# A change to a kernel

A Trainium2 kernel in raw Bass. Each change is traced through the code before it is run; then its result is given, and at the end why.

## The inputs

From the reference program:

~~~python
kernel_name = 'mk_gnn_preln_d2_gnn_r8_1e8d78'
~~~

The reference program's inputs, by name, type and shape:

~~~text
x: float32 [3750, 256]
src: int32 [120000]
dst: int32 [120000]
edge_type_8: int32 [120000]
L0_gnn_conv_weights: float32 [8, 4, 256, 64]
L0_gnn_attn_l: float32 [8, 4, 64]
L0_gnn_attn_r: float32 [8, 4, 64]
L0_gnn_h_bias: float32 [256]
L1_gnn_basis: float32 [4, 256, 256]
L1_gnn_comp: float32 [8, 4]
L1_gnn_loop_w: float32 [256, 256]
L1_gnn_h_bias: float32 [256]
L1_gnn_ln_gamma: float32 [256]
L1_gnn_ln_beta: float32 [256]
~~~

## The kernel

This version passes the check below. Parts that the changes do not touch are left out, as marked.

~~~python
from contextlib import ExitStack
import concourse.bass as bass
import numpy as np
from concourse import mybir
N, E, D, NREL, NH, HD = 3750, 120000, 256, 8, 4, 64
NB = 30
TAIL = N - (NB - 1) * 128
PAIRS = (E + NB * 255) // 256
CH = 2 * PAIRS
G = 32
KT = -(-CH // 128)
PAD = KT * 128 - CH
GROUPS = [(PAD, G - PAD)] + [(k, G) for k in range(G, KT * 128, G)]
ER, EC = 125, 960
PARTS = (slice(0, 112), slice(112, ER))
EP = E + 128
ROW0 = D + NH
FAR = 1048576.0
NEG = -1e30
CUT = 1e31
BIG = float(2.0**100)
F32, I32, BF16, FR = mybir.dt.float32, mybir.dt.int32, mybir.dt.bfloat16, mybir.dt.float32r
UPPER = -4096
ND = 5
CUTS = 15
TURN = 22
ALU = mybir.AluOpType
ACT = mybir.ActivationFunctionType
AX = mybir.AxisListType.X
VE, SE = mybir.EngineType.DVE, mybir.EngineType.Activation
def program(nc, x, src, dst, et, w0, al, ar, hb0, basis, comp, loopw, hb1, gam, bet, out):
    tab0 = nc.dram_tensor("tab0", [NB * 128 * NREL, ROW0], F32).ap()
    tab1 = nc.dram_tensor("tab1", [NB * 128 * NREL, D], F32).ap()
    w1d = [nc.dram_tensor(f"w1d{i}", [128, 2, 2304], F32).ap() for i in range(2)]
    sdst = nc.dram_tensor("sdst", [EP, 1], F32).ap()
    skey = nc.dram_tensor("skey", [EP, 1], F32).ap()
    okey = nc.dram_tensor("okey", [E], F32).ap()
    place = nc.dram_tensor("place", [N, 1], F32).ap()
    dlt = nc.dram_tensor("dlt", [KT * 128, 128], BF16).ap()
    typ = nc.dram_tensor("typ", [KT * 128, 128], BF16).ap()
    qd = nc.dram_tensor("qd", [KT * 128, 127], F32).ap()
    maskd = nc.dram_tensor("maskd", [6, KT, 4, 4, G], F32).ap()
    rtot = nc.dram_tensor("rtot", [ER], F32).ap()
    ctx = ExitStack()
    with ctx:
        def sb(name, shape, dt=F32):
            return ctx.enter_context(nc.sbuf_tensor(name, shape, dt))
        def sem(name):
            return ctx.enter_context(nc.semaphore(name))
        def over(name, shape, dt, at):
            return nc.alloc_sbuf_tensor_at(name, shape, dt, offset=at)[tuple(slice(None) for _ in shape)]
        X = sb("X", [128, NB, D])
        acc_at = nc.sbuf_base
        ACC = sb("ACC", [128, NB * ROW0])
        z_at = nc.sbuf_base
        Z = sb("Z", [128, 2 * G * ROW0])
        FE = Z[:, :].rearrange("p (s k f) -> p s k f", s=2, f=ROW0)
        ST = [Z[:, a:a + 2 * NREL * ROW0].rearrange("p (s r f) -> p s r f", s=2, f=ROW0) for a in (0, G * ROW0)]
        z0 = 2 * NREL * ROW0
        W0 = Z[:, z0:z0 + 4096].rearrange("p (c n) -> p c n", c=2)
        BAS = Z[:, z0 + 4096:z0 + 6144].rearrange("p (c b o) -> p c b o", c=2, b=4)
        PRD = Z[:, z0 + 6144:z0 + 8192]
        oh_at = nc.sbuf_base
        OHZ = sb("OHZ", [128, 2 * G * 128])
        OH = OHZ[:, :].rearrange("p (s k d) -> p s k d", s=2, d=128)
        ERB = ACC[:, 6656:6656 + NB * 32]
        DLB = OHZ[:, G * 128:].bitcast(BF16).rearrange("p (s k e) -> p s k e", s=2, e=128)
        ALR = (OHZ[:, 4800:6848], Z[:, z0 + 4096:z0 + 6144])
        DN, SN, TN, KN, JN = (OHZ[0:ER, EC * i:EC * (i + 1)] for i in range(5))
        TK = OHZ[:, 4800:5824].rearrange("p (t e) -> p t e", e=128)
        TL = OHZ[:, 5824:6848].rearrange("p (t e) -> p t e", e=128)
        H = OHZ[:, 6848:7360].rearrange("p (s f) -> p s f", s=2)
        H1 = OHZ[:, 6144:6912].rearrange("p (s f) -> p s f", s=3)
        MR = OHZ[0:48, 7360:7872].rearrange("p (g h k) -> p g h k", g=4, h=4)
# ... lines 75 to 77 left out
        DL = sb("DL", [128, KT * 128], BF16)
        KI = sb("KI", [128, KT * 128], I32)
        TD = sb("TD", [128, KT, 128])
        TY = TD[:, :, :].rearrange("p t e -> p (t e)").bitcast(BF16).rearrange("p (s c) -> p s c", s=2)
        iob = sb("iob", [128, 128])
        IDX = sb("IDX", [128, 130])
        before, ident, after = IDX[:, 0:128], IDX[:, 1:129], IDX[:, 2:130]
# ... lines 85 to 90 left out
        WH = (over("wh0", [128, 2, 2048], FR, acc_at), over("wh1", [128, 2, 2048], FR, z_at + 4 * 4160))
        WX = (over("wx0", [128, 2, 2048], FR, z_at + 4 * z0 + 32768), over("wx1", [128, 2, 2048], FR, z_at))
        WL = (over("wlh", [128, 2, 256], FR, oh_at + 4 * 4608), over("wlx", [128, 2, 256], FR, oh_at + 4 * 5120))
        HX = (over("hx0", [128, 2, 2, 256], FR, acc_at + 16384), over("hx1", [128, 2, 2, 256], FR, z_at + 4 * 12480))
        HXA = over("hxa", [128, 2, ND, 256], FR, dl_at)
        ELB = sb("ELB", [128, ND, 32])
        HM = [t[:, a:a + 512].rearrange("p (s f) -> p s f", s=2) for t, a in ((ACC, 5120), (OHZ, 5632))]
        MT = ACC[:, 5632:7680]
# ... lines 99 to 127 left out
        ERM = sb("ERM", [128, 1024])
        TLB = ERM[:, 0:512].bitcast(BF16).rearrange("p (t e) -> p t e", e=128)
        TYB = ERM[:, 512:1024].bitcast(BF16).rearrange("p (t e) -> p t e", e=128)
        LW = [ERM[:, 512 * i:512 * i + 512].rearrange("p (c o) -> p c o", c=2) for i in range(2)]
        ERG = sb("ERG", [128, G // 2, 96], BF16)
        TI = OHZ[:, 1920:2944].bitcast(I32).rearrange("p (t e) -> p t e", e=128)
# ... lines 134 to 137 left out
        EV = sb("EV", [128, G * 4])
        E2 = sb("E2", [128, G * 4])
        QQ = sb("QQ", [128, 129])
        FW = sb("FW", [128, 128])
        BW = sb("BW", [128, 128])
        MX = sb("MX", [128, 128])
        ZR = sb("ZR", [128, 128])
        EX = sb("EX", [128, 128])
        PK = sb("PK", [128, 2])
        RV = sb("RV", [1, 2, 128])
        MK = sb("MK", [1, 6, 128])
        MA = sb("MA", [128, 6, KT])
        MB = sb("MB", [128, 4, KT])
        MC = sb("MC", [128, 2, KT])
        sf = sb("sf", [1, 128])
        tb = sb("tb", [1, 128])
        CF = sb("CF", [1, 2, 128])
        CC = sb("CC", [128, 2])
# ... lines 156 to 167 left out
        PB = [ctx.enter_context(nc.psum_tensor(f"PB{i}", [128, 512], F32)) for i in range(8)]
# ... lines 169 to 171 left out
        def sort_if_needed(e):
# ... lines 173 to 175 left out
            def hold(s, to):
                e.wait_ge(s, to)
                e.sem_inc(q_1, 1)
            def chain(s, base):
                done = [0]
                def link(ins):
                    ins.then_inc(s, 1)
                    done[0] += 1
                    hold(s, base + done[0])
                return link, done
            def total(link, to):
                w = 64
                while w:
                    link(e.tensor_tensor(tree[:, 0:w], tree[:, 0:w], tree[:, w:2 * w], ALU.add))
                    w //= 2
                link(e.tensor_copy(to, tree[:, 0:1]))
# ... lines 192 to 224 left out
            with e.If(e.value_load(flag[0:1, 0:1], min_val=0, max_val=E) > 0):
# ... lines 226 to 245 left out
                e.wait_ge(q_0, 48)
                e.dma_start(eq[:, 0:ER], rtot.rearrange("(o q) -> o q", o=1).to_broadcast([ER, ER])).then_inc(q_0, 16)
                e.wait_ge(q_0, 64)
                link(e.memset(tree, 0.0))
# ... lines 250 to 263 left out
        s_m, s_w1p, s_er, s_dp, s_nx, s_mt, s_mr = (sem(f"s_{n}") for n in ("m", "w1p", "er", "dp", "nx", "mt", "mr"))
        s_tu, s_sc, s_ty, s_es, s_oh, s_pick, s_eg = (sem(f"s_{n}") for n in ("tu", "sc", "ty", "es", "oh", "pick", "eg"))
        s_e2, s_et, s_pk, s_row, s_rv, s_cf, s_cc = (sem(f"s_{n}") for n in ("e2", "et", "pk", "row", "rv", "cf", "cc"))
        s_z, s_fx, s_mx, s_zr, s_xr, s_wt, s_fm1, s_ff, s_ef = (
            sem(f"s_{n}") for n in ("z", "fx", "mx", "zr", "xr", "wt", "fm1", "ff", "ef"))
        s_sr, s_pair, s_add, s_acc, s_o1, s_ge, s_id, s_ap, s_pl = (
            sem(f"s_{n}") for n in ("sr", "pair", "add", "acc", "o1", "ge", "id", "ap", "pl"))
        s_nmean, s_sq, s_gm, s_first = (sem(f"s_{n}") for n in ("nmean", "sq", "gm", "first"))
# ... lines 272 to 292 left out
        NG = len(GROUPS)
        full = (NB - 1) * 128
        XS = ((0, 2), (2, 6), (6, 14), (14, 22), (22, NB - 1))
        NORMS = [(0, 2), (2, 6)] + [(a, a + 3) for a in range(6, NB, 3)]
        NPAIR = CH // 2
        FIN = 11
        def x_of(k):
            return next((i for i, (a, b) in enumerate(XS) if k < b), len(XS))
        def norm_of(b):
            return next(i for i, (a, c) in enumerate(NORMS) if b < c) + 1
        def hx_of(layer, b, i):
            return HXA[:, i, b, :] if layer == 0 and b < ND else HX[layer][:, i, b % 2, :]
        def product_no(layer, b, j):
            if layer == 0 and b < ND:
                return 4 * b + j + 1 if j < 4 else 4 * ND + b + 1
            return 5 * (NB * layer + b) + j + 1
        def h_of(layer, b):
            return H[:, b % 2, :] if layer == 0 else H1[:, b % 3, :]
        def reuses_hx(layer, b):
            return b > 1 and (layer == 1 or b >= ND + 2)
        def pair_no(g, q):
            return (GROUPS[g][0] - PAD) // 2 + q
        def quarters(g):
            return -(-GROUPS[g][1] // 8)
        def batch_no(g, c):
            return sum(quarters(i) for i in range(g)) + c // 8
        def halves(g):
            return 2 if GROUPS[g][1] > 4 else 1
        def scored(g, half):
            return sum(halves(i) for i in range(g)) + half + 1
        def all_scored(g):
            return scored(g, halves(g) - 1)
        def mask_loads(g):
            return 1 if GROUPS[g][1] == G else 4
        def added_in_turn(g):
            return 0 if GROUPS[g][1] <= 8 else 3 if GROUPS[g][1] <= 16 else 4
        def landed(layer, g, k):
            if layer == 0:
                return d_fe[g % 2][0], sum(16 * GROUPS[i][1] for i in range(g % 2, g + 1, 2))
            before = sum(16 * GROUPS[i][1] for i in range(g % 2, NG, 2)) if k == 0 else 0
            return d_fe[g % 2][k], before + sum(16 * max(0, min(8, GROUPS[i][1] - 8 * k)) for i in range(g % 2, g + 1, 2))
        def alone(b):
            return b % 5 in (0, 2)
        def so_far(b, kind):
            return sum(alone(k) == kind for k in range(b + 1))
        class Order:
            def __init__(self, own):
                self.own, self.count, self.past = own, {}, []
            def of(self, s=None):
                s = s or self.own
                self.count[s.num] = n = self.count.get(s.num, 0) + 1
                self.past = [(s, n), *self.past[:1]]
                return s, 1
            def last(self, k=1):
                return self.past[k - 1]
        def head_rows(n):
            return (lambda t: t.rearrange("p (h k) -> p h k", h=4),
                    lambda t: t.rearrange("p (h k) -> p h k", h=4)[:, :, 0],
                    lambda t: t.rearrange("p (h k) -> p h k", h=4)[:, :, n - 1])
        cgv, g0, m0, fz, fe, fm = (g4[:, i, :] for i in range(6))
        rings = (6, 7, 1, 0), (6, 7, 1, 2, 3, 4)
        def bank(p):
            return PB[rings[0][p % 4] if p < NPAIR else rings[1][(p - NPAIR) % 6]]
        def by_chunk(t):
            return t.rearrange("(t p) -> p t", p=128)
# ... lines 358 to 360 left out
        def _(sp):
            def load_x(i):
                a, b = XS[i]
                sp.dma_start(X[:, a:b, :], x[a * 128:b * 128, :].rearrange("(b p) f -> p b f", p=128)).then_inc(d_x[i], 16)
# ... lines 365 to 369 left out
            for a, t in enumerate((al, ar)):
                sp.dma_start(ALR[a], t.rearrange("(o r) h d -> o (r h d)", o=1).to_broadcast([128, 2048])).then_inc(d_a[a], 16)
            def load_behind(b):
                if b == 0:
# ... lines 374 to 395 left out
            for layer in range(2):
                to = (tab0, tab1)[layer].rearrange("(b p r) f -> b p r f", p=128, r=NREL)
                for b in range(NB):
                    i = NB * layer + b
                    if layer == 0 and b == ND - 1:
                        sp.wait_ge(s_fr, 8)
                        for c in range(2):
                            sp.dma_start(BAS[:, c, :, :], basis.rearrange("b (c p) o -> c p b o", p=128)[c]).then_inc(d_b[c], 16)
                    if layer == 0 and b == ND:
                        sp.wait_ge(s_tl, ND)
                        for k in range(ND):
                            sp.dma_start(to[k][:, :, D:ROW0], ELB[:, k, :].rearrange("p (r h) -> p r h", h=4)).then_inc(d_el, 16)
                    sp.wait_ge(s_ev, 3 * i + 3)
                    sp.wait_ge(s_e0, i + 1)
                    late = layer == 0 and b < ND
                    if not late:
                        sp.wait_ge(s_tl, i + 1)
                    width = D if layer == 1 or late else ROW0
                    sp.dma_start(to[b][:, :, 0:width], ST[layer][:, b % 2, :, 0:width]).then_inc(d_tab[b % 2], 16)
                    if layer == 0:
                        load_behind(b)
                    if layer == 0 and b == ND + 1:
                        sp.wait_ge(s_key, 1)
                        for p in PARTS:
# ... lines 420 to 422 left out
                        for p in PARTS:
                            sp.dma_start(sdst[0:E, 0].rearrange("(p c) -> p c", c=EC)[p, :], JN[p, :]).then_inc(d_key[2], 16)
                    if layer == 0 and b == ND + 2:
                        sp.wait_ge(s_pad, 2)
                        sp.dma_start(skey[E:EP, 0].rearrange("(p c) -> p c", p=1), SN[0:1, 0:128]).then_inc(d_key[3], 16)
                        sp.dma_start(sdst[E:EP, 0].rearrange("(p c) -> p c", p=1), SN[0:1, 128:256]).then_inc(d_key[4], 16)
                    if layer == 0 and b == TURN:
                        sp.wait_ge(s_loc, 2)
                        sp.dma_start(dlt.rearrange("(t p) e -> p t e", p=128), TLB[:, :, :]).then_inc(d_dlt, 16)
# ... lines 432 to 439 left out
                def load_targets(g):
                    k0, n = GROUPS[g]
                    sp.dma_start(DLB[:, g % 2, 0:n, :].rearrange("p k e -> p (k e)"),
                                 dlt[k0:k0 + n, :].rearrange("(o k) e -> o (k e)", o=1).to_broadcast([128, n * 128])
                                 ).then_inc(d_dlb[g % 2], 16)
                def load_types(g):
                    k0, n = GROUPS[g]
                    a = -(-n // 8)
                    sp.dma_start(TY[0:32 * a, g % 2, 0:128 * n // a],
                                 typ[k0:k0 + n, :].rearrange("(a k) e -> a (k e)", a=a).unsqueeze(1).to_broadcast([a, 32, 128 * n // a])
                                 ).then_inc(d_ty[g % 2], 16)
                def load_masks(g):
                    k0, n = GROUPS[g]
                    w = 4 // mask_loads(g)
                    for h in range(0, 4, w):
                        sp.dma_start(MK[:, :, n * h:n * h + n * w],
                                     maskd[:, k0 // 128, k0 % 128 // G, h:h + w, k0 % G:k0 % G + n].rearrange("(o i) h k -> o i (h k)", o=1)).then_inc(d_gm, 16)
                def load_steps(g):
                    k0, n = GROUPS[g]
                    sp.dma_start(QQ[0:4 * n, 1:128],
                                 qd[k0:k0 + n, :].unsqueeze(0).to_broadcast([4, n, 127])).then_inc(d_gq, 16)
                sp.wait_ge(d_dlt, 16)
                sp.wait_ge(s_er, 1)
# ... lines 463 to 484 left out
                sp.wait_ge(d_lws, 32)
                sp.wait_ge(s_pair, pair_no(NG - 2, G // 4))
                sp.dma_start(WX[1].bitcast(F32), w1d[1][:, :, 0:2048]).then_inc(d_wj[1], 16)
                sp.wait_ge(s_pair, pair_no(NG - 1, 0))
                sp.dma_start(WH[1].bitcast(F32), w1d[0][:, :, 0:2048]).then_inc(d_wj[0], 16)
                for i in range(2):
# ... lines 491 to 502 left out
        def _(pool):
# ... lines 504 to 527 left out
            for j in range(4):
                pool.wait_ge(d_w[j], 16)
            pool.dma_start(cmp_[:, :], comp.rearrange("(o r) b -> o (r b)", o=1).to_broadcast([128, 32])).then_inc(d_m[4], 16)
            for i, t in enumerate((hb0, hb1, gam, bet)):
                pool.dma_start(rows[:, i, :], t.rearrange("(o n) -> o n", o=1).to_broadcast([128, D])).then_inc(d_m[i], 16)
            pool.wait_ge(s_zero, 2)
            pool.dma_start(nxi[0:ER - 1, :], dst[EC:E].rearrange("(p c) -> p c", c=EC)[:, 0:1]).then_inc(d_e[2], 16)
# ... lines 535 to 549 left out
            def relation_weights(c, relations):
                for r in relations:
                    w = (PRD, W0[:, 0, :])[c][:, 256 * r:256 * r + 256]
                    pool.tensor_scalar(w, BAS[:, c, 0, :], cmp_[:, 4 * r:4 * r + 1], None, ALU.mult).then_inc(*o.of())
                    for b in range(1, 4):
                        pool.wait_ge(*o.last())
                        pool.tensor_scalar(MT[:, 512:768], BAS[:, c, b, :], cmp_[:, 4 * r + b:4 * r + b + 1],
                                           None, ALU.mult).then_inc(*o.of())
                        pool.wait_ge(*o.last())
                        pool.tensor_tensor(w, w, MT[:, 512:768], ALU.add).then_inc(
                            *o.of(s_w1p if r == NREL - 1 and b == 3 else None))
# ... lines 561 to 573 left out
            def fetch(layer, g, tab, width):
                k0, n = GROUPS[g]
                for k in range(n):
                    if k % 8 == 0 and g >= 2:
                        pool.wait_ge(s_pair, NPAIR * layer + min(pair_no(g - 2, k // 2 + 4), pair_no(g - 1, 0)))
                    at = bass.IndirectOffsetOnAxis(ap=KI[:, k0 + k:k0 + k + 1], axis=0)
                    pool.indirect_dma_start(FE[:, g % 2, k, 0:width], None, tab, at).then_inc(d_fe[g % 2][k // 8 * layer], 16)
# ... lines 581 to 600 left out
        def _(dv):
# ... lines 602 to 613 left out
            dv.wait_ge(*o.last())
            dv.tensor_scalar(pick[:, :], key16[:, :], own[:, 0:1], None, ALU.is_equal).then_inc(*o.of(s_pick))
            def norm_scale(a, b, no):
                dv.wait_ge(*o.last())
                dv.tensor_scalar(ve[:, a:b], mv[:, a:b, 1], 1e-5, None, ALU.add).then_inc(*o.of(s_ve))
                dv.wait_ge(s_sd, no)
                dv.reciprocal(rs[:, a:b], sd[:, a:b]).then_inc(*o.of())
                dv.wait_ge(*o.last())
                dv.scalar_tensor_tensor(nmr[:, a:b], mv[:, a:b, 0], -1.0, rs[:, a:b], ALU.mult,
                                        ALU.mult).then_inc(*o.of(s_nm))
            def first_stats(k):
                dv.wait_ge(d_x[x_of(k)], 16)
                dv.wait_ge(*o.last(2))
                dv.bn_stats(st6[:, k, :], X[:, k, :]).then_inc(*o.of())
                dv.wait_ge(*o.last())
                dv.bn_aggr(mv[:, k, :], st6[:, k, :]).then_inc(*o.of())
            def first_norm(i):
                a, b = NORMS[i]
                for k in range(a, b):
                    first_stats(k)
                norm_scale(a, b, i + 1)
            def split(raw, rest, tmp):
                dv.wait_ge(*o.last())
                dv.tensor_scalar(tmp.bitcast(I32), raw.bitcast(I32), UPPER, None, ALU.bitwise_and).then_inc(*o.of(s_wm))
                dv.wait_ge(*o.last())
                dv.tensor_tensor(rest, raw, tmp, ALU.subtract).then_inc(*o.of(s_wx))
            def flat(t):
                return t.rearrange("p c n -> p (c n)")
# ... lines 642 to 654 left out
            def fold(i):
                a, c, u = i // 4, i // 2 % 2, i % 2
                n, w = slice(1024 * u, 1024 * u + 1024), 32 * a + 16 * u
                dv.wait_ge(s_fm, i + 1)
                dv.wait_ge(*o.last(2))
                dv.tensor_reduce(wel[:, c, w:w + 16], PRD[:, n].rearrange("p (n d) -> p n d", d=HD), AX,
                                 ALU.add).then_inc(*o.of(s_fr))
            def first_columns(layer, b):
                s, i = b % 2, NB * layer + b
                dv.wait_ge(s_mm, product_no(layer, b, 0))
                if b > 1:
                    dv.wait_ge(d_tab[s], 16 * (NB // 2 * layer + b // 2))
                dv.wait_ge(*o.last(2))
                dv.tensor_copy(ST[layer][:, s, 0:2, 0:D], PB[0][:, :].rearrange("p (r f) -> p r f", r=2)).then_inc(*o.of(s_e0))
            def split_weights(c, half):
                raw = (PRD, W0[:, 0, :])[c][:, 1024 * half:1024 * half + 1024]
                up = (W0[:, 1, :], BAS[:, :, :, :].rearrange("p c b o -> p (c b o)"))[c][:, 1024 * half:1024 * half + 1024]
                dv.wait_ge(s_w1p, c + 1)
                dv.tensor_scalar(up.bitcast(I32), raw.bitcast(I32), UPPER, None, ALU.bitwise_and).then_inc(*o.of())
                dv.wait_ge(*o.last())
                dv.tensor_tensor(raw, raw, up, ALU.subtract).then_inc(*o.of(s_ws if half else None))
            def split_loop():
                raw, up = (t.rearrange("p c o -> p (c o)") for t in LW)
                dv.wait_ge(d_lw, 16)
                dv.wait_ge(*o.last(2))
                dv.tensor_scalar(up.bitcast(I32), raw.bitcast(I32), UPPER, None, ALU.bitwise_and).then_inc(*o.of())
                dv.wait_ge(*o.last())
                dv.tensor_tensor(raw, raw, up, ALU.subtract).then_inc(*o.of(s_lw))
            def edge_counts():
# ... lines 684 to 707 left out
                dv.wait_ge(*o.last(2))
                dv.tensor_scalar(SN[0:1, 0:128], iob[0:1, :], 233.0, None, ALU.mult).then_inc(*o.of(s_pad))
                dv.wait_ge(*o.last(2))
                dv.memset(SN[0:1, 128:256], FAR).then_inc(*o.of(s_pad))
# ... lines 712 to 750 left out
                def over_chunks(t):
                    return t[:, :].unsqueeze(1).to_broadcast([128, KT, NB])
# ... lines 753 to 757 left out
                dv.tensor_tensor(t830[:, :, :], over_chunks(io30), bk[:, :].unsqueeze(2).to_broadcast([128, KT, NB]),
                                 ALU.is_equal).then_inc(*o.of())
                dv.wait_ge(*o.last())
                dv.tensor_tensor(t830[:, :, :], t830[:, :, :], over_chunks(bse), ALU.mult).then_inc(*o.of())
# ... lines 762 to 769 left out
                dv.wait_ge(*o.last())
                dv.tensor_scalar(off[:, :], off[:, :], float(E), None, ALU.min).then_inc(*o.of())
                dv.wait_ge(*o.last())
                dv.tensor_copy(offi[:, :], off[:, :]).then_inc(*o.of(s_off))
                dv.wait_ge(*o.last())
                dv.tensor_scalar(lo[:, :], bk[:, :], 128.0, None, ALU.mult).then_inc(*o.of())
                dv.wait_ge(*o.last())
                dv.tensor_scalar(bkc[:, :], bk[:, :], float(NB - 1), None, ALU.min).then_inc(*o.of(s_bkc))
                yield
                dv.wait_ge(s_bt, 1)
# ... lines 780 to 805 left out
            def masks():
# ... lines 807 to 819 left out
                dv.wait_ge(*o.last())
                dv.tensor_tensor(co, df, dp, ALU.is_equal).then_inc(*o.of(s_m))
                dv.wait_ge(*o.last())
                dv.tensor_tensor(dl, df, dl, ALU.is_equal).then_inc(*o.of())
                dv.wait_ge(*o.last())
                dv.tensor_tensor(gr, co, dl, ALU.mult).then_inc(*o.of())
# ... lines 826 to 841 left out
                dv.tensor_copy(MR, PB[5][0:48, 384:512].rearrange("p (g k) -> p g k", g=4).unsqueeze(2)
                               .to_broadcast([48, 4, 4, G])).then_inc(*o.of(s_mr))
            def last_columns(layer, b):
                s, i = b % 2, NB * layer + b
                dv.wait_ge(s_mm, product_no(layer, b, 4))
                dv.wait_ge(*o.last(2))
                if layer == 0:
                    p = PB[4 + (b < ND and b % 2)]
                    to = ELB[:, b, :] if b < ND else ST[0][:, s, :, D:ROW0]
                    el = p[:, 0:32] if b < ND else p[:, 0:32].rearrange("p (r h) -> p r h", h=4)
# ... lines 852 to 858 left out
            def weights(j):
                n = slice(512 * j, 512 * j + 512)
                dv.wait_ge(d_w[j], 16)
                for c in range(2):
                    i = 2 * j + c
                    if j > 1:
                        dv.wait_ge(s_wh, i - 3)
                    split(W0[:, c, n], WX[0][:, c, n], MT[:, 512 * (i % 4):512 * (i % 4) + 512])
# ... lines 867 to 874 left out
            for b in range(NB):
# ... lines 876 to 886 left out
                if b >= ND:
                    last_columns(0, b)
                elif b == ND - 1:
                    for k in range(ND):
                        last_columns(0, k)
                if b == 3:
                    first_norm(2)
                elif b > 3 and b + 5 < NB:
                    first_stats(b + 5)
                if b > 3 and b % 3 == 0 and b + 3 < NB:
                    norm_scale(b + 3, b + 6, 3 + (b - 3) // 3)
                if b >= ND - 1:
# ... lines 899 to 918 left out
            def load_places(g):
                k0, n = GROUPS[g]
                at = nc.values_load_multi_w_load_instructions(
                    b260[k0 // 128:k0 // 128 + 1, k0 % 128 // 2:(k0 % 128 + n) // 2], engines=[VE],
                    min_val=0, max_val=(NB - 1) * ROW0, skip_runtime_bounds_check_because=
                    "the number of the block is clamped to NB - 1 on the chip")[1]
                for i, v in enumerate(at):
                    places[pair_no(g, i)] = v
            def add(i, width, done):
                a = ACC[:, bass.ds(places[i], width)]
                previous = o.last()
                dv.wait_ge(s_pair, done + i + 1)
                dv.tensor_tensor(a, a, bank(done + i)[:, 0:width], ALU.add).wait_op(*previous, "sem-ge").then_inc(*o.of(s_add))
            def types(g):
                n = GROUPS[g][1]
                rows_, w = 32 * -(-n // 8), 64 * min(n, 8)
                dv.wait_ge(d_ty[g % 2], 16 * (g // 2 + 1))
                for i in range(0, 128 * min(n, 8), 512):
                    dv.wait_ge(s_sc, scored(g, i // 512))
                    dv.scalar_tensor_tensor(ERM[0:rows_, i:i + min(512, 2 * w - i)], TY[0:rows_, g % 2, i:i + min(512, 2 * w - i)], own[0:rows_, 1:2],
                                            PB[2 + i // 512][0:rows_, 0:min(512, 2 * w - i)], ALU.is_equal, ALU.mult).then_inc(*o.of(s_ty))
            def onehot0(g, c):
                k0, n = GROUPS[g]
                w = min(8, n - c)
                if g:
                    dv.wait_ge(s_pair, min(pair_no(g - 1, c // 2 + 4), pair_no(g, 0)))
                dv.tensor_tensor(OH[:, 0, c:c + w, :], DL[:, k0 + c:k0 + c + w].unsqueeze(2).to_broadcast([128, w, 128]),
                                 lanes.unsqueeze(1).to_broadcast([128, w, 128]), ALU.is_equal).then_inc(*o.of(s_oh))
            def scale_rows(g, c):
                s, n = g % 2, GROUPS[g][1]
                w = min(8, n - c)
                f = FE[:, s, c:c + w, 0:D].rearrange("p k (h d) -> p k h d", h=4)
                weights = PB[5][:, 256:256 + 4 * n].rearrange("p (h k) -> p k h", h=4)[:, c:c + w, :]
                dv.wait_ge(*o.last(2))
                dv.tensor_tensor(f, f, weights.unsqueeze(3).to_broadcast([128, w, 4, HD]),
                                 ALU.mult).then_inc(*o.of(s_sr))
            def attend(g):
                k0, n = GROUPS[g]
                R, s = 4 * n, g % 2
                hk, first, final = head_rows(n)
                et_, etr = PB[4][0:R, 0:128], PB[4][0:R, 127::-1]
                qf, qb = QQ[0:R, 0:128], QQ[0:R, 128:0:-1]
                ga, gb, mf, mb, co, gr = (MK[:, i, 0:R] for i in range(6))
# ... lines 962 to 987 left out
                L, B = RV[:, 0, 0:R], RV[:, 1, 0:R]
# ... lines 989 to 1035 left out
            def rescale(g):
                at = places[pair_no(g, 0)]
                a = ACC[:, bass.ds(at, D)].rearrange("p (h d) -> p h d", h=4)
                den = ACC[:, bass.ds(dv.snap(at + D, min_val=D, max_val=(NB - 1) * ROW0 + D), 4)]
                dv.wait_ge(*o.last())
                dv.tensor_tensor(a, a, F4[:, :].unsqueeze(2).to_broadcast([128, 4, HD]), ALU.mult).then_inc(*o.of())
                dv.wait_ge(*o.last(2))
                dv.tensor_tensor(den, den, F4[:, :], ALU.mult).then_inc(*o.of())
            lanes, shift, gamma = PB[5][:, 384:512], PB[0][:, 0:256], PB[5][:, 0:256]
            dv.wait_ge(*o.last())
            dv.tensor_copy(lanes, iob[:, :]).then_inc(*o.of())
            dv.wait_ge(*o.last())
            types(0)
            load_places(0)
            onehot0(0, 0)
            for g in range(NG):
                k0, n = GROUPS[g]
                q0 = pair_no(g, 0)
                begun, before = (added_in_turn(g - 1), GROUPS[g - 1][1] // 2) if g else (0, 0)
                steps = attend(g)
                next(steps)
                next(steps)
                for q in range(begun, min(5, before)):
                    add(q0 - before + q, ROW0, 0)
                next(steps)
                for q in range(5, min(8, before)):
                    add(q0 - before + q, ROW0, 0)
                next(steps)
                for q in range(8, min(11, before)):
                    add(q0 - before + q, ROW0, 0)
                next(steps, None)
                scale_rows(g, 0)
                for q in range(11, before):
                    add(q0 - before + q, ROW0, 0)
                if g:
                    rescale(g)
                for c in range(8, n, 8):
                    scale_rows(g, c)
                    if c == 8:
                        for q in range(3):
                            add(q0 + q, ROW0, 0)
                    if c == 16:
                        add(q0 + 3, ROW0, 0)
                if g + 1 < NG:
                    types(g + 1)
                for c in range(8, n, 8):
                    onehot0(g, c)
                if g + 1 < NG:
                    onehot0(g + 1, 0)
                    load_places(g + 1)
            for q in range(added_in_turn(NG - 1), GROUPS[NG - 1][1] // 2):
                add(pair_no(NG - 1, q), ROW0, 0)
            def finish(b):
                s = b % 2
                a = ACC[:, ROW0 * b:ROW0 * b + D].rearrange("p (h d) -> p h d", h=4)
                dv.wait_ge(*o.last())
                dv.tensor_scalar(dn4[:, s, :], ACC[:, ROW0 * b + D:ROW0 * (b + 1)], 1e-30, None, ALU.max).then_inc(*o.of())
                dv.wait_ge(*o.last())
                dv.reciprocal(rc4[:, s, :], dn4[:, s, :]).then_inc(*o.of())
                dv.wait_ge(*o.last())
                dv.tensor_tensor(H0[:, s, :].rearrange("p (h d) -> p h d", h=4), a,
                                 rc4[:, s, :].unsqueeze(2).to_broadcast([128, 4, HD]), ALU.mult).then_inc(*o.of())
                dv.wait_ge(*o.last())
                dv.tensor_tensor(H0[:, s, :], H0[:, s, :], rows[:, 0, :], ALU.add).then_inc(*o.of())
# ... lines 1100 to 1119 left out
            def onehot(g):
                k0, n = GROUPS[g]
                if g >= 2:
                    dv.wait_ge(s_pair, NPAIR + pair_no(g - 1, 0))
                dv.tensor_tensor(OH[:, g % 2, 0:n, :], DL[:, k0:k0 + n].unsqueeze(2).to_broadcast([128, n, 128]),
                                 lanes.unsqueeze(1).to_broadcast([128, n, 128]), ALU.is_equal).then_inc(*o.of(s_o1))
            dv.wait_ge(s_mm, 10 * NB)
            dv.wait_ge(s_hi, 2 * NB)
# ... lines 1128 to 1132 left out
            onehot(1)
            for g in range(NG):
                k0, n = GROUPS[g]
                load_places(g)
# ... lines 1137 to 1140 left out
                for q in range(n // 2):
                    add(pair_no(g, q), D, NPAIR)
                if g + 2 < NG:
                    onehot(g + 2)
            def stats(first):
                for b in range(first, first + 10):
                    dv.wait_ge(s_ge, b + 1)
                    dv.wait_ge(*o.last(2))
                    dv.bn_stats(st6[:, b, :], ACC[:, ROW0 * b:ROW0 * b + D]).then_inc(*o.of())
                    dv.wait_ge(*o.last())
                    dv.bn_aggr(mv[:, b, :], st6[:, b, :]).then_inc(*o.of())
# ... lines 1152 to 1177 left out
        def _(ac):
            o = Order(o_act)
            def root(a, b, no):
                ac.wait_ge(s_ve, no)
                ac.activation(sd[:, a:b], ve[:, a:b], ACT.Sqrt).then_inc(*o.of(s_sd))
            def relu(layer, b):
                s, i = b % 2, NB * layer + b
                ac.wait_ge(s_nm, norm_of(b) if layer == 0 else FIN + b)
                if layer == 0 and b > 1:
                    ac.wait_ge(s_tr, i - 1)
                if layer == 1 and b > 2:
                    ac.wait_ge(s_tl, i - 2)
                ac.activation(h_of(layer, b), X[:, b, :], ACT.Relu, bias=nmr[:, b:b + 1],
                              scale=rs[:, b:b + 1]).then_inc(*o.of(s_h))
            def upper(layer, b):
                s, i = b % 2, NB * layer + b
                ac.wait_ge(s_hm, i + 1)
                if reuses_hx(layer, b):
                    ac.wait_ge(s_mm, product_no(layer, b - 2, 4))
                ac.activation(hx_of(layer, b, 0), HM[layer][:, s, :], ACT.Copy).then_inc(*o.of(s_hi))
            def columns(layer, b, j):
                s, i = b % 2, NB * layer + b
                ac.wait_ge(s_mm, product_no(layer, b, j))
                if b > 1:
                    ac.wait_ge(d_tab[s], 16 * (NB // 2 * layer + b // 2))
                ac.activation(ST[layer][:, s, 2 * j:2 * j + 2, 0:D], PB[j][:, :].rearrange("p (r f) -> p r f", r=2),
                              ACT.Copy).then_inc(*o.of(s_ev))
            root(0, 2, 1)
            for layer in range(2):
# ... lines 1207 to 1239 left out
                def turned(g):
                    d = DLB[:, g % 2, 0:GROUPS[g][1], :].rearrange("p k e -> p (k e)")
                    ac.wait_ge(d_dlb[g % 2], 16 * (g // 2 + 1))
                    ac.activation(d, d, ACT.Abs, bias=kid[:, 0:1], scale=-1.0).then_inc(*o.of())
                    ac.wait_ge(*o.last())
                    ac.activation(d, d, ACT.Relu, bias=ones[:, 0:1], scale=-1.0).then_inc(*o.of(s_tu))
                def stage(g):
                    k0, n = GROUPS[g]
                    at = nc.values_load_multi_w_load_instructions(
                        b32[k0 // 128:k0 // 128 + 1, k0 % 128 // 2:(k0 % 128 + n) // 2], engines=[SE],
                        min_val=0, max_val=(NB - 1) * 32, skip_runtime_bounds_check_because=
                        "the number of the block is clamped to NB - 1 on the chip")[1]
                    if g:
                        ac.wait_ge(s_sc, all_scored(g - 1))
                    for q in range(n // 2):
                        ac.activation(ERG[:, q, :].rearrange("p (i r) -> p i r", i=3), ER3[:, :, bass.ds(at[q], 32)],
                                      ACT.Copy).then_inc(*o.of(s_eg if q == n // 2 - 1 else None))
# ... lines 1257 to 1260 left out
                for g in range(NG):
                    k0, n = GROUPS[g]
                    R = 4 * n
# ... lines 1264 to 1277 left out
            def scaled(first):
                ac.wait_ge(s_nm, FIN + NB + first // 10)
                for b in range(first, first + 10):
                    a = ACC[:, ROW0 * b:ROW0 * b + D]
                    if not alone(b):
                        ac.activation(a, a, ACT.Identity, bias=nmr[:, b:b + 1], scale=rs[:, b:b + 1]).then_inc(*o.of(s_id))
# ... lines 1284 to 1296 left out
        def _(pe):
            def flip(layer, b):
                s, i = b % 2, NB * layer + b
                pe.wait_ge(s_h, i + 1)
                if b > 1:
                    pe.wait_ge(s_lo, i - 1)
                pe.transpose(PB[6 + s][:, 0:128], h_of(layer, b)[:, 0:128], ident[:, :])
                pe.transpose(PB[6 + s][:, 128:256], h_of(layer, b)[:, 128:256], ident[:, :]).then_inc(s_tr, 1)
            def product(layer, b, to, parts):
                for i in range(2):
                    hx = hx_of(layer, b, i)
                    for c in range(2):
                        for u in range(2 - i):
                            last = pe.matmul(to, hx[:, 128 * c:128 * c + 128], parts[u](c),
                                             start=(i == 0 and c == 0 and u == 0), stop=(i == 1 and c == 1))
                last.then_inc(s_mm, 1)
            def columns(layer, b, j):
                i = NB * layer + b
                if b == 0 and layer == 0:
                    pe.wait_ge(s_wh, 2 * j + 2)
                    pe.wait_ge(s_wx, 2 * j + 2)
                if b == 0 and layer == 1 and j == 0:
                    pe.wait_ge(d_wj[0], 16)
                    pe.wait_ge(d_wj[1], 16)
                if j == 0:
                    pe.wait_ge(s_hi, i + 1)
                    pe.wait_ge(s_lo, i + 1)
                if b and j == 0:
                    pe.wait_ge(s_e0, i)
                elif b:
                    pe.wait_ge(s_ev, 3 * (i - 1) + j)
                product(layer, b, PB[j][:, :], [lambda c, w=w: w[:, c, 512 * j:512 * j + 512] for w in (WH[layer], WX[layer])])
            def rest(layer, b):
                i, n = NB * layer + b, 64 if layer == 0 else 256
                if b == 0 and layer == 0:
                    pe.wait_ge(s_wh, 9)
                    pe.wait_ge(s_wx, 9)
                elif b == 0:
                    pe.wait_ge(d_wj[2], 16)
                    pe.wait_ge(d_wj[3], 16)
                else:
                    pe.wait_ge(s_tl, i - (layer == 0 and b < ND))
                product(layer, b, PB[4 + (layer == 0 and b < ND and b % 2)][:, 0:n], [lambda c, w=w: w[:, c, :] for w in ((weh, wex) if layer == 0 else WL)])
            pair = 0
            def weigh(g, q, width, slot):
                nonlocal pair
                if 4 <= pair < NPAIR:
                    pe.wait_ge(s_add, pair - 3)
                if pair >= NPAIR + 6:
                    pe.wait_ge(s_add, pair - 5)
                p = bank(pair)[:, 0:width]
                pe.matmul(p, OH[:, slot, 2 * q, :], FE[:, g % 2, 2 * q, 0:width], start=True, stop=False)
                pe.matmul(p, OH[:, slot, 2 * q + 1, :], FE[:, g % 2, 2 * q + 1, 0:width],
                          start=False, stop=True).then_inc(s_pair, 1)
                pair += 1
            pe.wait_ge(s_const, 1)
            flip(0, 0)
            for b in range(NB):
# ... lines 1355 to 1360 left out
                if b >= ND:
                    rest(0, b)
                elif b == ND - 1:
                    for k in range(ND):
                        rest(0, k)
# ... lines 1366 to 1381 left out
            def scores(g, half):
                k0, n = GROUPS[g]
                if half == 0:
                    pe.wait_ge(s_eg, g + 1)
                    if g == 0:
                        pe.wait_ge(s_ev, 3 * NB)
                        pe.wait_ge(s_tl, NB)
                for m in (2 * half, 2 * half + 1):
                    for a in range(-(-n // 8)):
                        q = 4 * a + m
                        if q >= n // 2:
                            continue
                        for i in range(3):
                            last = pe.matmul(PB[2 + half][32 * a:32 * a + 32, 256 * (m % 2):256 * (m % 2) + 256],
                                             ERG[:, q, 32 * i:32 * i + 32],
                                             DLB[:, g % 2, 2 * q:2 * q + 2, :].rearrange("p k e -> p (k e)"),
                                             start=(i == 0), stop=(i == 2))
                last.then_inc(s_sc, 1)
            def select(g):
                n = GROUPS[g][1]
                parts = -(-n // 8)
                pe.wait_ge(s_ty, all_scored(g))
                if g == 0:
                    pe.wait_ge(s_pick, 1)
                for j in range(min(n, 8)):
                    to = PB[4][:, 128:256].rearrange("p (a k h) -> p a k h", a=4, h=4)[:, 0:parts, j, :]
                    last = pe.matmul(to, ERM[0:32 * parts, 128 * j:128 * j + 128],
                                     pick[0:32 * parts, 0:4 * parts].rearrange("p (a h) -> p a h", h=4), start=True, stop=True)
                last.then_inc(s_es, 1)
            def late(g, a, b):
                for q in range(a, min(b, GROUPS[g][1] // 2)) if g >= 0 else ():
                    if q % 4 == 0:
                        pe.wait_ge(s_oh if q else s_sr, batch_no(g, 2 * q) + 1)
                    weigh(g, q, ROW0, 0)
            pe.wait_ge(s_minus, 1)
            pe.wait_ge(s_const, 2)
            pe.wait_ge(s_m, 1)
            dl, co, no, none = MB[:, 1, :], MA[:, 4, :], MK[0:1, 0, 0:KT], MK[0:1, 1, 0:KT]
            pe.matmul(PB[5][:, 256:256 + KT], before, dl, start=True, stop=False)
            pe.matmul(PB[5][:, 257:256 + KT], MX[:, :], dl[:, 0:KT - 1], start=False, stop=False)
            pe.matmul(PB[5][:, 256:256 + KT], ident[0:1, :], no, start=False, stop=True).then_inc(s_dp, 1)
            pe.wait_ge(s_m, 3)
            pe.matmul(PB[5][:, 264:264 + KT], after, co, start=True, stop=False)
            pe.matmul(PB[5][:, 264:263 + KT], ZR[:, :], co[:, 1:KT], start=False, stop=False)
            pe.matmul(PB[5][:, 264:264 + KT], ident[0:1, :], none, start=False, stop=True).then_inc(s_nx, 1)
            pe.wait_ge(s_m, 4)
            pe.transpose(PB[5][0:48, 384:512], MA[:, :, :].rearrange("p i t -> p (i t)"), ident[:, :]).then_inc(s_mt, 1)
            for half in range(halves(0)):
                scores(0, half)
            select(0)
            pe.wait_ge(s_acc, 1)
            for g in range(NG):
                k0, n = GROUPS[g]
                R = 4 * n
                pe.wait_ge(s_e2, g + 1)
                pe.transpose(PB[4][0:R, 0:128], E2[:, 0:R], ident[:, :]).then_inc(s_et, 1)
                late(g - 1, 4, 5)
                pe.wait_ge(s_pk, g + 1)
                pe.transpose(PB[5][0:1, 0:R], PK[0:R, 0:1], ident[0:R, 0:R])
                pe.transpose(PB[5][0:1, 128:128 + R], PK[0:R, 1:2], ident[0:R, 0:R]).then_inc(s_row, 1)
                late(g - 1, 5, 8)
                pe.wait_ge(s_cf, g + 1)
                pe.matmul(PB[4][0:R, 256:257], CF[:, 0, 0:R], ones[0:1, 0:1], start=True, stop=True)
                pe.matmul(PB[4][0:R, 257:258], CF[:, 1, 0:R], ones[0:1, 0:1], start=True, stop=True).then_inc(s_cc, 1)
                late(g - 1, 8, 11)
                pe.wait_ge(s_xr, g + 1)
                pe.transpose(PB[5][:, 256:256 + R], EX[0:R, :], ident[0:R, 0:R]).then_inc(s_wt, 1)
                if g:
                    pe.wait_ge(s_fm1, g)
                    pe.matmul(PB[4][:, 400:404], OH[0:1, 0, 0, :], fm, start=True, stop=True).then_inc(s_ff, 1)
                late(g - 1, 11, 16)
                if g + 1 < NG:
                    scores(g + 1, 0)
                late(g, 0, 3)
                if g + 1 < NG and halves(g + 1) > 1:
                    scores(g + 1, 1)
                late(g, 3, 4)
                if g + 1 < NG:
                    select(g + 1)
            late(NG - 1, 4, 16)
            pe.wait_ge(s_nm, FIN)
            flip(1, 0)
            for b in range(NB):
                columns(1, b, 0)
                columns(1, b, 1)
                if b + 1 < NB:
# ... lines 1468 to 1470 left out
                rest(1, b)
            for g in range(NG):
                n = GROUPS[g][1]
                pe.wait_ge(s_o1, g + 1)
# ... lines 1475 to 1478 left out
_INS = ['x', 'src', 'dst', 'edge_type_8', 'L0_gnn_conv_weights', 'L0_gnn_attn_l', 'L0_gnn_attn_r', 'L0_gnn_h_bias',
        'L1_gnn_basis', 'L1_gnn_comp', 'L1_gnn_loop_w', 'L1_gnn_h_bias', 'L1_gnn_ln_gamma', 'L1_gnn_ln_beta']
def kernel(**inputs):
# ... lines 1482 to 1485 left out
    for name in _INS:
# ... lines 1487 to 1491 left out
        args.append(nc.dram_tensor(f"in_{name}", a.shape, mybir.dt.from_np(a.dtype), kind="ExternalInput").ap())
    o = nc.dram_tensor("out_0", (N, D), F32, kind="ExternalOutput").ap()
# ... lines 1494 to 1497 left out
~~~

## The check

Each version is built for the chip and then run in the instruction-level simulator with its race detector on. The run must end, and the outputs must be finite and agree with the reference within bounds. A version can fail by a data race, a semaphore race, a deadlock, NaN or inf, wrong values, a read of memory that it has not written, or a refusal by the build. The simulator fills memory that was never written with NaN and refuses most reads of bytes that still belong to an earlier tile.

## Change 1, to the kernel above

~~~diff
--- before.py
+++ after.py
@@ -325,7 +325,9 @@
         def mask_loads(g):
             return 1 if GROUPS[g][1] == G else 4
         def added_in_turn(g):
-            return 0 if GROUPS[g][1] <= 8 else 3 if GROUPS[g][1] <= 16 else 4
+            return 0 if GROUPS[g][1] <= 8 else 9 if g == NG - 1 else 4
+        def cuts(g):
+            return (6, 10, 14) if g == NG - 1 else (5, 8, 11)
         def landed(layer, g, k):
             if layer == 0:
                 return d_fe[g % 2][0], sum(16 * GROUPS[i][1] for i in range(g % 2, g + 1, 2))
@@ -943,7 +945,7 @@
                 if g:
                     dv.wait_ge(s_pair, min(pair_no(g - 1, c // 2 + 4), pair_no(g, 0)))
                 dv.tensor_tensor(OH[:, 0, c:c + w, :], DL[:, k0 + c:k0 + c + w].unsqueeze(2).to_broadcast([128, w, 128]),
-                                 lanes.unsqueeze(1).to_broadcast([128, w, 128]), ALU.is_equal).then_inc(*o.of(s_oh))
+                                 (iob[:, :] if c and g == NG - 1 else lanes).unsqueeze(1).to_broadcast([128, w, 128]), ALU.is_equal).then_inc(*o.of(s_oh))
             def scale_rows(g, c):
                 s, n = g % 2, GROUPS[g][1]
                 w = min(8, n - c)
@@ -1055,30 +1057,35 @@
                 steps = attend(g)
                 next(steps)
                 next(steps)
-                for q in range(begun, min(5, before)):
+                cut = cuts(g)
+                for q in range(begun, min(cut[0], before)):
                     add(q0 - before + q, ROW0, 0)
                 next(steps)
-                for q in range(5, min(8, before)):
+                for q in range(cut[0], min(cut[1], before)):
                     add(q0 - before + q, ROW0, 0)
+                if g == NG - 1:
+                    onehot0(g, 8)
                 next(steps)
-                for q in range(8, min(11, before)):
+                for q in range(cut[1], min(cut[2], before)):
                     add(q0 - before + q, ROW0, 0)
+                if g == NG - 1:
+                    onehot0(g, 16)
                 next(steps, None)
                 scale_rows(g, 0)
-                for q in range(11, before):
+                for q in range(cut[2], before):
                     add(q0 - before + q, ROW0, 0)
                 if g:
                     rescale(g)
                 for c in range(8, n, 8):
                     scale_rows(g, c)
-                    if c == 8:
-                        for q in range(3):
+                    if c == 8 or g == NG - 1:
+                        for q in range(3 * (c // 8 - 1), 3 * (c // 8)):
                             add(q0 + q, ROW0, 0)
-                    if c == 16:
+                    elif c == 16:
                         add(q0 + 3, ROW0, 0)
                 if g + 1 < NG:
                     types(g + 1)
-                for c in range(8, n, 8):
+                for c in range(8 if g + 1 < NG else 24, n, 8):
                     onehot0(g, c)
                 if g + 1 < NG:
                     onehot0(g + 1, 0)
@@ -1412,6 +1419,8 @@
                 for q in range(a, min(b, GROUPS[g][1] // 2)) if g >= 0 else ():
                     if q % 4 == 0:
                         pe.wait_ge(s_oh if q else s_sr, batch_no(g, 2 * q) + 1)
+                        if q and g == NG - 1:
+                            pe.wait_ge(s_sr, batch_no(g, 2 * q) + 1)
                     weigh(g, q, ROW0, 0)
             pe.wait_ge(s_minus, 1)
             pe.wait_ge(s_const, 2)
@@ -1435,21 +1444,21 @@
                 R = 4 * n
                 pe.wait_ge(s_e2, g + 1)
                 pe.transpose(PB[4][0:R, 0:128], E2[:, 0:R], ident[:, :]).then_inc(s_et, 1)
-                late(g - 1, 4, 5)
+                late(g - 1, 4, cuts(g)[0])
                 pe.wait_ge(s_pk, g + 1)
                 pe.transpose(PB[5][0:1, 0:R], PK[0:R, 0:1], ident[0:R, 0:R])
                 pe.transpose(PB[5][0:1, 128:128 + R], PK[0:R, 1:2], ident[0:R, 0:R]).then_inc(s_row, 1)
-                late(g - 1, 5, 8)
+                late(g - 1, *cuts(g)[0:2])
                 pe.wait_ge(s_cf, g + 1)
                 pe.matmul(PB[4][0:R, 256:257], CF[:, 0, 0:R], ones[0:1, 0:1], start=True, stop=True)
                 pe.matmul(PB[4][0:R, 257:258], CF[:, 1, 0:R], ones[0:1, 0:1], start=True, stop=True).then_inc(s_cc, 1)
-                late(g - 1, 8, 11)
+                late(g - 1, *cuts(g)[1:3])
                 pe.wait_ge(s_xr, g + 1)
                 pe.transpose(PB[5][:, 256:256 + R], EX[0:R, :], ident[0:R, 0:R]).then_inc(s_wt, 1)
                 if g:
                     pe.wait_ge(s_fm1, g)
                     pe.matmul(PB[4][:, 400:404], OH[0:1, 0, 0, :], fm, start=True, stop=True).then_inc(s_ff, 1)
-                late(g - 1, 11, 16)
+                late(g - 1, cuts(g)[2], 16)
                 if g + 1 < NG:
                     scores(g + 1, 0)
                 late(g, 0, 3)
~~~

### Trace

1. The hunks in order.
 - `added_in_turn` gives 9 for the last group and loses its `<= 16` case. The new `cuts(g)` gives (6, 10, 14) for the last group, else (5, 8, 11).
 - `onehot0` reads `iob` in place of `lanes` (PB[5]) when `c` is nonzero in the last group. It writes OH slot 0 and counts `s_oh`.
 - The DVE group loop takes its cut points from `cuts(g)`. `onehot0(g, 8)` and `onehot0(g, 16)` move into the attend steps of the last group, and nine adds go among `scale_rows`. The tail `onehot0` loop starts at 24 there. Touched: `s_add`, `s_pair`, `s_oh`, `s_sr`, ACC, banks 6, 7, 1, 0.
 - `late` on PE gains an `s_sr` wait for `q > 0` in the last group.
 - The PE group loop uses the same cuts in its `late(g - 1, ...)` calls.

2. Constants. PAIRS = 127650 // 256 = 498, so CH = 996, KT = 8, PAD = 28. GROUPS is (28, 4), then 31 groups of 32, so NG = 32 and the last g is 31. Every n is 4 or 32, so no group needed the removed `<= 16` case. Group 0 still gives 0 and groups 1 to 30 give 4. `NG` is bound above both functions.

3. Other groups. For g < 31, `cut` = (5, 8, 11) and the ranges equal the old ones on both engines. At c = 8 the new range is `range(0, 3)`; at c = 16 the `elif` adds pair 3; the tail loop begins at 8. Group 1 has `before` = 2 and `begun` = 0, so it adds pairs 0 and 1 as earlier. Nothing changes before g = 31.

4. Is each pair added once at the end? Write pairs of group 30 as a0..a15 and of group 31 as b0..b15.
 - DVE at g = 31: `begun` = 4, so a4, a5; then a6..a9; then a10..a13; then a14, a15 after `scale_rows(31, 0)`.
 - With c = 8, 16, 24 the ranges are b0..b2, b3..b5, b6..b8. The tail `range(added_in_turn(NG - 1), 16)` adds b9..b15.
 - The order is unbroken, as `dv.wait_ge(s_pair, done + i + 1)` and PE's count on `s_add` need. `rescale(31)` still stands after a15 and before b0.

5. Can the four-bank ring deadlock in group 30's leftovers? `pe.wait_ge(s_add, pair - 3)` means pair p needs the add of p-4.
 - PE: a4, a5 need a0, a1, added during g = 30. These come before the `s_pk` wait, and DVE adds a4, a5 after the second `next`.
 - PE: a6..a9 come after `s_pk` and need a2..a5. a5 is added before the third `next`. None of these waits on `s_cf`, so DVE's adds a6..a9 before the fourth `next` can finish whether `s_cf` rises before or after them.
 - PE: a10..a13 follow `s_cf` and need a6..a9, already added. DVE adds them in the slot where the older code added a8..a10, after the same `s_cf` point.
 - PE: a14, a15 need a10, a11, and come after the same `s_xr` and `s_fm1` waits as before.
 The body of `attend` is partly left out. The pairs keep their old sides of each PE wait relative to the DVE slots, so no edge into an unseen step is turned round.

6. Do the early one-hots overwrite OH columns PE still reads?
 - `onehot0(31, 8)` writes chunks 8..15, read by a4..a7. It waits for `min(pair_no(30, 8), pair_no(31, 0))`: a0..a7 finished. PE issues a6, a7 without needing anything after this point, so the wait is met.
 - `onehot0(31, 16)` writes chunks 16..23, read by a8..a11, and waits for a0..a11. PE reaches a11 after `s_cf`, raised by then.
 - `onehot0(31, 24)` waits for a15. The `fm` product reads only `OH[0:1, 0, 0, :]`, chunk 0, which these calls leave alone.

7. Is `iob` a legal and equal operand? `iob` is its own F32 `[128, 128]` SBUF tensor, and `lanes` was filled by `dv.tensor_copy(lanes, iob[:, :])`. The values match. DL and `iob` both start at partition 0, so the different-quadrant hang in the Trainium skill's VectorE page does not apply. The swap matters for the moved calls: during `attend` PE writes PB[5] with `PB[5][0:1, 0:R]` and `PB[5][:, 256:256 + R]`, and the Trainium skill's PSUM page makes a DVE read of the same bank and quadrant a collision even at other columns. With `iob` the moved calls touch no PSUM at all.

8. Are `s_oh` counts still in batch order? The calls run (30,8), (30,16), (30,24), (31,0), then (31,8), (31,16), (31,24). `batch_no(31, c) + 1` therefore keeps its meaning.

9. Earlier, `s_oh` for c = 8 implied that group 31's rows had been scaled, because the one-hots came after every `scale_rows`. Is that now lost? Yes for `s_oh`, but `if q and g == NG - 1: pe.wait_ge(s_sr, batch_no(g, 2 * q) + 1)` covers q = 4, 8, 12. b4..b7 read FE chunks 8..15 after `scale_rows(31, 8)`, and `scale_rows` counts in batch order. q = 0 takes `s_sr` as before.

10. Does group 31 progress?
 - b0..b3 need a12..a15, added before `rescale`; they need scale batch 0, done.
 - DVE: scale 8, add b0..b2. Scale 16, add b3, b4, b5; PE has b4, b5 once scale 8, one-hot 8 and adds b0, b1 are in.
 - Scale 24, add b6, b7, b8. b8 needs one-hot 16, scale 16 and add b4, all earlier in DVE's order.
 - One-hot 24 follows, with no wait on any b pair beyond a15. b12 then needs it and add b8, both present. b9..b15 finish in the tail. The last PE pair b15 needs b11, which waits for nothing later.

11. Does an inserted one-hot spoil DVE's `o.last` chains? `onehot0` does not wait for the add before it and puts `(s_oh, n)` on top of `past`. The next `o.last(2)` names the step's own write of `CC` or `F4`, issued after add a9 or a13, each of which waited for its predecessor, so the prior step is covered. A following `o.last()` names the one-hot; the PSUM page calls VectorE's queue strict FIFO, and the add only writes ACC, which the later ACC readers reach through further adds: a10 after the next step's own chain, and a14 after `scale_rows(31, 0)`. Group 0 runs the same steps with no adds between, so the generator's last-link references cannot depend on an add being on top.

12. Bank use of the interleaved adds: b pairs live in banks 6, 7, 1, 0, and each reuse waits for its add. `scale_rows` reads PB[5], which PE no longer writes after `s_wt` of group 31. The layer-1 weight loads wait on `s_pair` thresholds for a pairs, whose count is unchanged.

13. Weighing. The riskiest new access is PE's read of FE rows in b4 onward after `s_oh` stopped vouching for scaling; the added `s_sr` wait closes it. Next is the PB[5] read during attend, closed by `iob`. The steps of `attend` are unseen, but every moved add and wait keeps its side of them. The forecast is a pass.

Verdict before the run: it passes the check (chance of passing: 87 in 100).

### Result

The version passed the check. It also gave the right result on a Trainium2 chip.

## Why change 1 passed

A near version failed with a data race:

~~~text
PsumBankConflict: PSUM bank conflict (core 0): DVE READ(PB5) and the earlier PE WRITE(PB5) both use PSUM bank 5, partitions 0-31, and nothing orders them: the earlier instruction is PE instruction #3913 and engine DVE is only synchronized with PE instructions through #3912.
Prior Instruction I-30813 :  PE Matmult wait:S[s_xr]>=32 out=[dt.float32@PB5_set+256:[[512, 128], [1, 128]]] in=[dt.float32@IDX_set+1:[[130, 128], [1, 128]], dt.float32@EX_set:[[128, 128], [1, 128]]] start_tensor_calc=True stop_tensor_calc=True is_transpose=True tile_size=(128, 128) tile_position=(0, 0)  update:S[s_wt]++1
[cut]
~~~

From that version to this one:

~~~diff
--- before.py
+++ after.py
@@ -946,5 +946,5 @@
                     dv.wait_ge(s_pair, min(pair_no(g - 1, c // 2 + 4), pair_no(g, 0)))
                 dv.tensor_tensor(OH[:, 0, c:c + w, :], DL[:, k0 + c:k0 + c + w].unsqueeze(2).to_broadcast([128, w, 128]),
-                                 lanes.unsqueeze(1).to_broadcast([128, w, 128]), ALU.is_equal).then_inc(*o.of(s_oh))
+                                 (iob[:, :] if c and g == NG - 1 else lanes).unsqueeze(1).to_broadcast([128, w, 128]), ALU.is_equal).then_inc(*o.of(s_oh))
             def scale_rows(g, c):
                 s, n = g % 2, GROUPS[g][1]
~~~

The easiest place to break is the early one-hot work. `onehot0(g, 8)` and `onehot0(g, 16)` now run between the steps of `attend` for group 31. `lanes` is `PB[5][:, 384:512]`, and PE still writes that bank there, last with the transpose into `PB[5][:, 256:256 + R]`. Disjoint columns do not help: the Trainium skill's PSUM page states that two engines on one bank and 32-partition quadrant collide whatever the columns.

The line that prevents it is `(iob[:, :] if c and g == NG - 1 else lanes)`. `iob` is in SBUF and holds the values that `lanes` was copied from.

The near version kept `lanes`. Its message pairs a DVE read of PB5 with the PE write that waits `S[s_xr]>=32`, the `pe.wait_ge(s_xr, g + 1)` transpose of group 31. The DVE instruction is not printed; it is likely `onehot0(g, 16)`, issued before the final `next(steps, None)`.

In the kernel before the change the `lanes` reads of these two calls came after `attend` and after `scale_rows`, which itself reads that transpose's output. The ordering wait is in left-out lines.

The other risk is unscaled rows reaching PE once `s_oh` rises early. `pe.wait_ge(s_sr, batch_no(g, 2 * q) + 1)` closes it; no shown run tests its absence.

The trace in hindsight. The forecast was right. Step 7 decided it: it named the PB[5] collision and the `iob` operand that avoids it, which the near version's message confirms. Step 9 closed the scaling risk by the added wait.

Step 5, "keep their old sides of each PE wait", and step 13, "every moved add and wait keeps its side of them", are false. On PE, a5 moved from after the `s_pk` wait to before it, a8 and a9 likewise across `s_cf`, and a11 to a13 across `s_xr`; their DVE adds moved one slot earlier too. What holds is that each add still has its PE pair ahead of it and the ring needs only adds already issued.

Steps 5 and 11 rest on the left-out body of `attend`; the pass settles them for the simulator, and the chip run gave right values.

To carry over. When DVE work is moved into a stretch where PE still writes a PSUM bank, check every operand of the moved instruction for that bank, constants parked in other columns included. When a semaphore is raised earlier, check what else it used to vouch for.
